# Graph attention layer over edges with node sums, residual and normalisation

A Trainium2 kernel in raw Bass, and a series of changes to it. Each change is traced through the code, then its result is given.

The kernel projects node rows into key, value and query tables in DRAM, then walks 100,000 edges in 196 groups of 512. On the windowed paths Pool gathers table rows into the `kv` ring, PE forms edge features and picks queries out of an 80-node window, DVE forms clipped head scores and weighs the values, and ACT takes the exponentials. PE sums each group's messages into one of two `ps_seg` banks, and DVE adds that bank into `acc_t` at a base loaded at run time. Finished blocks of up to 512 nodes are divided, added to `x_n`, normalised and stored, either while the loop still runs or after it; a `general` path serves inputs whose windows do not fit. Five engine programs run side by side, ordered against one another by semaphores, most of whose counts are written per group, per ring slot or per step.

## The inputs

The reference program's inputs, by name, type and shape:

~~~text
x: float32 [6250, 96]
src: int32 [100000]
dst: int32 [100000]
edge_attr_96: float32 [100000, 96]
L0_gnn_Wq: float32 [96, 96]
L0_gnn_bq: float32 [96]
L0_gnn_Wk: float32 [96, 96]
L0_gnn_bk: float32 [96]
L0_gnn_We: float32 [96, 96]
L0_gnn_be: float32 [96]
L0_gnn_Wv: float32 [96, 96]
L0_gnn_bv: float32 [96]
~~~

## The kernel

This version passes the check below. Parts that the changes do not touch are left out, as marked.

~~~python
import math
from contextlib import ExitStack
import numpy as np
import concourse.bass as bass
from concourse import mybir
F32 = mybir.dt.float32
BF16 = mybir.dt.bfloat16
I32 = mybir.dt.int32
U32 = mybir.dt.uint32
ALU = mybir.AluOpType
ACT = mybir.ActivationFunctionType
AX_X = mybir.AxisListType.X
P = 128
N_NODES, N_EDGES = 6250, 100000
HEADS, HEAD_DIM = 8, 12
DIM = HEADS * HEAD_DIM
SUMS = DIM + HEADS
EPS_Z, EPS_NORM, CLIP = 1e-6, 1e-5, 5.0
GROUP_TILES = 4
GROUP = GROUP_TILES * P
GROUPS = -(-N_EDGES // GROUP)
TILES = -(-N_EDGES // P)
EDGES_PADDED = GROUPS * GROUP
PAIRS = GROUPS // 2
QUAD = 4
QUADS = GROUPS // QUAD
WINDOW = 80
EARLY = 8
NODE_TILES = -(-N_NODES // P)
TABLE_TILES = NODE_TILES + 1
TABLE_ROWS = TABLE_TILES * P
STAGE = 10
STAGES = TABLE_TILES // STAGE
KVQ = 3 * DIM
X_PARTS = 10
X_PARTS_FROM, X_PARTS_EVERY = 2 * EARLY, 4
SPAN = 512
SPANS = -(-(N_NODES + 1) // SPAN)
ACC_NODES = SPANS * SPAN
FINAL_TILES = 4
STEP_NODES = FINAL_TILES * P
STEPS = -(-NODE_TILES // FINAL_TILES)
FINAL_RING = 3
KV_RING, EA_RING, REL_RING, QWIN_RING, PICK_RING, MSG_RING = 17, 2, 2, 8, 4, 3
GENERAL, WINDOWED, STREAMED = 0, 1, 2
IN_RANGE = "the least of node numbers below N_NODES, and of N_NODES where edges are padded"
FINISHED_AFTER = [math.ceil(GROUPS * math.sqrt((step + 1) * STEP_NODES / N_NODES)) + 1 for step in range(STEPS - 1)]
LAG_TRANSPOSE, LAG_DIVIDE, LAG_SQUARE, LAG_RSTD, LAG_NORMALISE = 3, 4, 5, 6, 7
STREAMED_STEPS = sum(after + LAG_NORMALISE < GROUPS for after in FINISHED_AFTER)
def tiles_of(group):
    return min(GROUP_TILES, TILES - group * GROUP_TILES)
def edges_in(tile):
    return min(P, N_EDGES - tile * P)
def steps_at(group, lag, streamed):
    return [s for s in range(STREAMED_STEPS) if FINISHED_AFTER[s] + lag == group] if streamed else []
def steps_left(streamed):
    return range(STREAMED_STEPS if streamed else 0, STEPS)
def tiles_in(step):
    return min(FINAL_TILES, NODE_TILES - step * FINAL_TILES)
def stores_of(step):
    first, n = step * FINAL_TILES, tiles_in(step)
    whole = min(n, N_NODES // P - first)
    return [(0, whole, P)] * (whole > 0) + [(whole, 1, N_NODES % P)] * (whole < n)
def stores_before(step):
    return sum(len(stores_of(s)) for s in range(step % FINAL_RING, step, FINAL_RING))
def build(nc, xT, x_rows, src_cols, dst_cols, dst_rows, eaT, weights, biases, ones, out):
    assert GROUPS % QUAD == 0 and TABLE_TILES % STAGE == 0 and STAGE % 2 == 0
    assert N_NODES + WINDOW <= ACC_NODES and N_NODES + P <= TABLE_ROWS + 1
    assert X_PARTS_FROM + X_PARTS * X_PARTS_EVERY < FINISHED_AFTER[0]
    assert EA_RING == REL_RING and WINDOW <= P
    assert EARLY < KV_RING and tiles_of(EARLY) == GROUP_TILES
    kv_table = nc.dram_tensor("kv_table", [TABLE_ROWS, 2 * DIM], F32).ap()
    q_table = nc.dram_tensor("q_table", [TABLE_ROWS, DIM], F32).ap()
    rel_rows_dram = nc.dram_tensor("rel_rows_dram", [GROUPS, GROUP], BF16).ap()
    base_dram = nc.dram_tensor("base_dram", [GROUPS], F32).ap()
    span_dram = nc.dram_tensor("span_dram", [GROUPS], F32).ap()
    with ExitStack() as ctx:
        def sb(name, shape, dt):
            return ctx.enter_context(nc.sbuf_tensor(name, shape, dt))
        def two_banks(name):
            return ctx.enter_context(nc.psum_tensor(name, [P, 2, 512], F32))
        def sem(name):
            return ctx.enter_context(nc.semaphore(name))
        iota_i = sb("iota_i", [P, SPAN], I32)
        iota = sb("iota", [P, SPAN], F32)
        part_i = sb("part_i", [P, 1], I32)
        neg_part = sb("neg_part", [P, 1], F32)
        ident = sb("ident", [P, P], F32)
        eps_norm = sb("eps_norm", [P, 1], F32)
        sqrt_eps = sb("sqrt_eps", [P, 1], F32)
        x_both = sb("x_both", [P, TABLE_ROWS], F32)
        x_t = x_both[0:DIM + 1, :]
        x_n = x_both[:, 0:TABLE_TILES * DIM].rearrange("p (t d) -> p t d", d=DIM)
        w_all = sb("w_all", [DIM + 1, 4 * DIM], F32)
        w_kvq, w_kv = w_all[:, 0:KVQ], w_all[:, 0:2 * DIM]
        w_q, w_e = w_all[:, 2 * DIM:KVQ], w_all[:, KVQ:4 * DIM]
        early_t = sb("early_t", [DIM + 1, 2, GROUP], F32)
        node_stage = sb("node_stage", [P, 2, STAGE, KVQ], F32)
        stage_row = node_stage[:].rearrange("p a t d -> p (a t d)")
        result_cols, msg_cols = 2 * FINAL_RING * FINAL_TILES * DIM, MSG_RING * GROUP_TILES * SUMS
        results = stage_row[:, 0:result_cols].rearrange(
            "p (b s t d) -> p b s t d", b=2, s=FINAL_RING, t=FINAL_TILES)
        msg = stage_row[:, result_cols:][:, 0:msg_cols].rearrange(
            "p (s t c) -> p s t c", s=MSG_RING, t=GROUP_TILES)
        pick = stage_row[:, result_cols + msg_cols:][:, 0:PICK_RING * GROUP_TILES * WINDOW].rearrange(
            "p (s t n) -> p s t n", s=PICK_RING, t=GROUP_TILES)
        h, y = results[:, 0], results[:, 1]
        src_idx = sb("src_idx", [P, GROUPS * GROUP_TILES], U32)
        dst_idx = sb("dst_idx", [P, GROUPS * GROUP_TILES], U32)
        dst_f = sb("dst_f", [P, GROUPS * GROUP_TILES], F32)
        rel_f = sb("rel_f", [P, GROUPS * GROUP_TILES], F32)
        base_all = sb("base_all", [P, GROUPS], F32)
        rows_i = sb("rows_i", [PAIRS, 2, GROUP], I32)
        rows_rel = sb("rows_rel", [PAIRS, 2, GROUP], BF16)
        row_min = sb("row_min", [PAIRS, 2], F32)
        row_max = sb("row_max", [PAIRS, 2], F32)
        row_span = sb("row_span", [PAIRS, 2], F32)
        span_row = sb("span_row", [1, GROUPS], F32)
        span_max = sb("span_max", [1, 1], F32)
        least_after = sb("least_after", [1, STREAMED_STEPS], F32)
        step_end = sb("step_end", [1, STREAMED_STEPS], F32)
        room = sb("room", [1, STREAMED_STEPS], F32)
        room_min = sb("room_min", [1, 1], F32)
        fits = sb("fits", [1, 1], F32)
        streams = sb("streams", [1, 1], F32)
        base_i = sb("base_i", [1, GROUPS], I32)
        path_i = sb("path_i", [1, 1], I32)
        kv = sb("kv", [P, KV_RING, GROUP_TILES, 2 * DIM], F32)
        ea = sb("ea", [DIM + 1, EA_RING, QUAD * GROUP], F32)
        rel_bc = sb("rel_bc", [WINDOW, REL_RING, QUAD * GROUP], BF16)
        q_win = sb("q_win", [WINDOW, QWIN_RING, DIM], F32)
        distance = sb("distance", [WINDOW, 2, GROUP], BF16)
        pick_t = sb("pick_t", [WINDOW, 3, GROUP], F32)
        kq = sb("kq", [P, 2, GROUP_TILES, DIM], F32)
        kqe = sb("kqe", [P, 2, GROUP_TILES, DIM], F32)
        clipped = sb("clipped", [P, 2, GROUP_TILES, HEADS], F32)
        acc_t = sb("acc_t", [SUMS, ACC_NODES], F32)
        rows_f = acc_t[0:PAIRS, 0:2 * GROUP].rearrange("p (j e) -> p j e", j=2)
        g_src = sb("g_src", [P, GROUP_TILES], U32)
        g_dst = sb("g_dst", [P, GROUP_TILES], U32)
        g_dst_f = sb("g_dst_f", [P, GROUP_TILES], F32)
        g_q = sb("g_q", [P, GROUP_TILES, DIM], F32)
        g_pick = kv[:, EARLY:].rearrange("p s t d -> p (s t d)")[:, 0:GROUP_TILES * SPAN].rearrange(
            "p (t n) -> p t n", t=GROUP_TILES)
        z_inv = sb("z_inv", [P, FINAL_RING, FINAL_TILES, HEADS], F32)
        z_eps = sb("z_eps", [P, FINAL_RING, FINAL_TILES, HEADS], F32)
        total = sb("total", [P, FINAL_RING, FINAL_TILES], F32)
        neg_mean = sb("neg_mean", [P, FINAL_RING, FINAL_TILES], F32)
        var = sb("var", [P, FINAL_RING, FINAL_TILES], F32)
        std = sb("std", [P, FINAL_RING, FINAL_TILES], F32)
        rstd = sb("rstd", [P, FINAL_RING, FINAL_TILES], F32)
        shift = sb("shift", [P, FINAL_RING, FINAL_TILES], F32)
        ps_table = [two_banks(name) for name in ("ps_e", "ps_q", "ps_seg", "ps_last")]
        ps_e, ps_q, ps_seg, (ps_node, ps_dve) = ([banks[:, 0, :], banks[:, 1, :]] for banks in ps_table)
        ps_early_kv, ps_early_t = ps_e + ps_seg, [ps_node, ps_dve]
        window_iota = ps_dve[:, 0:WINDOW]
        score = ps_dve[:, 2 * P:2 * P + 2 * GROUP_TILES * HEADS].rearrange(
            "p (b t h) -> p b t h", b=2, t=GROUP_TILES)
        l_x = [sem(f"l_x{i}") for i in range(STAGES)]
        l_w = sem("l_w")
        l_src_early = sem("l_src_early")
        l_src = sem("l_src")
        l_rows = sem("l_rows")
        l_dst = sem("l_dst")
        l_xn = sem("l_xn")
        c_xones = sem("c_xones")
        c_ones = sem("c_ones")
        c_iota = sem("c_iota")
        c_id0 = sem("c_id0")
        c_ident = sem("c_ident")
        c_float = sem("c_float")
        c_acc = sem("c_acc")
        c_window = sem("c_window")
        c_wq = sem("c_wq")
        t_mm = sem("t_mm")
        t_copy = sem("t_copy")
        d_table = [sem(f"d_table{i}") for i in range(2)]
        x_tr = sem("x_tr")
        x_copy = sem("x_copy")
        x_mm = sem("x_mm")
        x_kv = sem("x_kv")
        r_chain = sem("r_chain")
        r_store = sem("r_store")
        r_rel = sem("r_rel")
        r_load = sem("r_load")
        r_cols = sem("r_cols")
        r_ready = sem("r_ready")
        e_kv = [sem(f"e_kv{i}") for i in range(KV_RING)]
        e_ea = [sem(f"e_ea{i}") for i in range(EA_RING)]
        e_rel = [sem(f"e_rel{i}") for i in range(REL_RING)]
        e_qwin = [sem(f"e_qwin{i}") for i in range(QWIN_RING)]
        e_dist = sem("e_dist")
        e_pt = sem("e_pt")
        e_e = sem("e_e")
        e_q = sem("e_q")
        e_kq = sem("e_kq")
        e_kqe = sem("e_kqe")
        e_sum = sem("e_sum")
        e_clip = sem("e_clip")
        e_exp = sem("e_exp")
        e_msg = sem("e_msg")
        e_seg = sem("e_seg")
        e_acc = sem("e_acc")
        g_free = sem("g_free")
        g_idx = sem("g_idx")
        g_step = sem("g_step")
        g_gather = sem("g_gather")
        g_ea = sem("g_ea")
        g_e = sem("g_e")
        g_clip = sem("g_clip")
        g_exp = sem("g_exp")
        g_pk = sem("g_pk")
        g_seg = sem("g_seg")
        g_chain = sem("g_chain")
        g_acc = sem("g_acc")
        f_tr = sem("f_tr")
        f_z = sem("f_z")
        f_div = sem("f_div")
        f_hx = sem("f_hx")
        f_total = sem("f_total")
# ... lines 221 to 226 left out
        f_out = [sem(f"f_out{i}") for i in range(FINAL_RING)]
        early_cols = EARLY * GROUP_TILES
        kv_store = kv_table.rearrange("(t p) d -> p t d", p=P)
        q_store = q_table.rearrange("(t p) d -> p t d", p=P)
        def path_of(eng):
            eng.wait_ge(r_ready, 1)
            return eng.value_load(path_i[0:1, 0:1], min_val=GENERAL, max_val=STREAMED)
        def bases_of(engine, quad):
            return nc.values_load_multi_w_load_instructions(
                base_i[0:1, quad * QUAD:(quad + 1) * QUAD], engines=[engine], min_val=0, max_val=N_NODES,
                skip_runtime_bounds_check_because=IN_RANGE)[1]
        def all_tables_stored(eng):
            for i in range(2):
                eng.wait_ge(d_table[i], 32 * len(range(i, STAGES, 2)))
        def by_path(eng, path, windowed, general):
            with eng.If(path == STREAMED):
                windowed(True)
            with eng.Else():
                with eng.If(path == WINDOWED):
                    windowed(False)
                with eng.Else():
                    general()
        block = ctx.enter_context(nc.Block())
        @block.sync
        def _(sp):
# ... lines 252 to 275 left out
            def load_quad(quad):
                slot = quad % EA_RING
                if quad >= EA_RING:
                    sp.wait_ge(e_e, QUAD * (quad - EA_RING + 1))
                sp.dma_start(ea[0:DIM, slot, :], eaT[:, quad * QUAD * GROUP:(quad + 1) * QUAD * GROUP]
                             ).then_inc(e_ea[slot], 16)
                if quad >= EA_RING:
                    sp.wait_ge(e_dist, QUAD * (quad - EA_RING + 1))
                sp.dma_start(rel_bc[:, slot, :], rel_quads[quad:quad + 1, :].to_broadcast([WINDOW, QUAD * GROUP])
                             ).then_inc(e_rel[slot], 16)
            sp.wait_ge(r_rel, 16)
            for quad in range(EA_RING):
                load_quad(quad)
            path = path_of(sp)
            def load_windows(quad):
                for group, base in enumerate(bases_of(mybir.EngineType.SP, quad), quad * QUAD):
                    slot = group % QWIN_RING
                    if group >= QWIN_RING:
                        sp.wait_ge(e_q, group - QWIN_RING + 1)
                    sp.dma_start(q_win[:, slot, :], q_table[bass.ds(base, WINDOW), :]).then_inc(e_qwin[slot], 16)
            def store_result(step):
                slot = step % FINAL_RING
                sp.wait_ge(f_y, step + 1)
                for tile, n, rows in stores_of(step):
                    first = (step * FINAL_TILES + tile) * P
                    sp.dma_start(out[first:first + (n - 1) * P + rows, :].rearrange("(t p) d -> p t d", p=rows),
                                 y[0:rows, slot, tile:tile + n, :]).then_inc(f_out[slot], 16)
            def all_stored():
                for slot in range(FINAL_RING):
                    sp.wait_ge(f_out[slot], 16 * sum(len(stores_of(s)) for s in range(slot, STEPS, FINAL_RING)))
            def windowed(streamed):
# ... lines 307 to 310 left out
                for quad in range(QUADS):
                    if quad + EA_RING < QUADS:
                        load_quad(quad + EA_RING)
                    if quad + 2 < QUADS:
                        load_windows(quad + 2)
                    while (streamed and stored < STREAMED_STEPS
                           and FINISHED_AFTER[stored] + LAG_NORMALISE < QUAD * quad):
                        store_result(stored)
                        stored += 1
                for step in range(stored, STEPS):
                    store_result(step)
                all_stored()
            def general():
                for slot in range(EA_RING):
                    sp.wait_ge(e_ea[slot], 16)
                    sp.wait_ge(e_rel[slot], 16)
                with sp.Fori(0, GROUPS) as group:
                    sp.wait_ge(g_free, group + 1)
                    sp.dma_start(ea[0:DIM, 0, 0:GROUP], eaT[:, bass.ds(group * GROUP, GROUP)]).then_inc(g_ea, 16)
                for step in range(STEPS):
                    store_result(step)
                all_stored()
            by_path(sp, path, windowed, general)
        @block.gpsimd
        def _(pool):
            nc.gpsimd.memset(ident[:], 0.0).then_inc(c_id0, 1)
            pool.wait_ge(c_id0, 1)
            nc.gpsimd.affine_select(out=ident[:], in_=ident[:], compare_op=ALU.not_equal, fill=1.0, base=0,
                                    pattern=[[-1, P]], channel_multiplier=1).then_inc(c_ident, 1)
            nc.gpsimd.iota(iota_i[:], pattern=[[1, SPAN]], base=0, channel_multiplier=0).then_inc(c_iota, 1)
            nc.gpsimd.iota(part_i[:], pattern=[[1, 1]], base=0, channel_multiplier=1).then_inc(c_iota, 1)
            def gather(rows, table, group, t, semaphore):
                tile = group * GROUP_TILES + t
                n = edges_in(tile)
                pool.indirect_dma_start(rows[0:n, :], None, table,
                                        bass.IndirectOffsetOnAxis(ap=src_idx[0:n, tile:tile + 1], axis=0)
                                        ).then_inc(semaphore, 16)
            pool.wait_ge(l_src_early, 16)
            for group in range(EARLY):
                for t in range(GROUP_TILES):
                    gather(kv[:, group, t, 0:DIM], x_rows, group, t, e_kv[group])
            pool.wait_ge(l_src, 16)
            all_tables_stored(pool)
            path = path_of(pool)
            def windowed(streamed):
                for group in range(EARLY, GROUPS):
                    slot = group % KV_RING
                    if group >= KV_RING:
                        pool.wait_ge(e_msg, group - KV_RING + 1)
                    for t in range(tiles_of(group)):
                        gather(kv[:, slot, t, :], kv_table, group, t, e_kv[slot])
            def general():
                pool.wait_ge(l_dst, 16)
                pool.wait_ge(x_kv, 2 * EARLY)
                with pool.Fori(0, GROUPS) as group:
                    pool.wait_ge(g_free, group + 1)
                    cols = bass.ds(group * GROUP_TILES, GROUP_TILES)
                    nc.gpsimd.tensor_copy(g_src[:], src_idx[:, cols]).then_inc(g_idx, 1)
                    nc.gpsimd.tensor_copy(g_dst[:], dst_idx[:, cols]).then_inc(g_idx, 1)
                    pool.wait_ge(g_idx, group * 2 + 2)
                    pool.sem_inc(g_step, 1)
                    for t in range(GROUP_TILES):
                        pool.indirect_dma_start(
                            kv[:, 0, t, :], None, kv_table,
                            bass.IndirectOffsetOnAxis(ap=g_src[:, t:t + 1], axis=0)).then_inc(g_gather, 16)
                        pool.indirect_dma_start(
                            g_q[:, t, :], None, q_table,
                            bass.IndirectOffsetOnAxis(ap=g_dst[:, t:t + 1], axis=0)).then_inc(g_gather, 16)
            by_path(pool, path, windowed, general)
        @block.scalar
        def _(act):
            act.dma_start(rows_i[:], dst_rows).then_inc(l_rows, 16)
            act.dma_start(x_t[DIM:DIM + 1, :], ones[0:1, :]).then_inc(c_xones, 16)
            act.dma_start(dst_idx[:], dst_cols).then_inc(l_dst, 16)
            act.dma_start(early_t[DIM:DIM + 1, :, :], ones[0:1, 0:2 * GROUP]).then_inc(c_ones, 16)
            act.dma_start(ea[DIM:DIM + 1, :, :], ones[0:1, 0:EA_RING * QUAD * GROUP]).then_inc(c_ones, 16)
            for pair in range(TABLE_TILES // 2):
                stage, t = divmod(2 * pair, STAGE)
                if stage >= 2 and t == 0:
                    act.wait_ge(d_table[stage % 2], 32 * (stage // 2))
                act.wait_ge(t_mm, pair + 1)
                nc.scalar.copy(node_stage[:, stage % 2, t:t + 2, :], ps_table[pair % 4][:, :, 0:KVQ]
                               ).then_inc(t_copy, 1)
            def early_kv(group):
                for half in range(2):
                    act.wait_ge(x_mm, 2 * group + half + 1)
                    nc.scalar.copy(kv[:, group, 2 * half:2 * half + 2, :],
                                   ps_early_kv[(2 * group + half) % 4][:, 0:4 * DIM].rearrange(
                                       "p (t d) -> p t d", t=2)).then_inc(x_kv, 1)
            for group in range(EARLY):
                early_kv(group)
            act.wait_ge(c_float, 2)
            path = path_of(act)
            def load_x_by_node(part):
                tiles = slice(part * TABLE_TILES // X_PARTS, (part + 1) * TABLE_TILES // X_PARTS)
                act.dma_start(x_n[:, tiles, :], x_rows.rearrange("(t p) d -> p t d", p=P)[:, tiles, :]
                              ).then_inc(l_xn, 16)
            def make_pick_t(group):
                quad, j, n = group // QUAD, group % QUAD, tiles_of(group) * P
                slot, b = quad % REL_RING, group % 2
                if j == 0:
                    act.wait_ge(e_rel[slot], 16 * (quad // REL_RING + 1))
                if group >= 3:
                    act.wait_ge(e_q, group - 2)
# ... lines 415 to 419 left out
            def exponentials(group):
                n = tiles_of(group)
                act.wait_ge(e_clip, group + 1)
                nc.scalar.activation(msg[:, group % MSG_RING, 0:n, DIM:SUMS], clipped[:, group % 2, 0:n, :], ACT.Exp
                                     ).then_inc(e_exp, 1)
            def squares(step):
# ... lines 426 to 437 left out
            def normalise(step):
                s, n = step % FINAL_RING, tiles_in(step)
                act.wait_ge(f_shift, step + 1)
                for t in range(n):
                    last = nc.scalar.activation(y[:, s, t, :], h[:, s, t, :], ACT.Identity,
                                                bias=shift[:, s, t:t + 1], scale=rstd[:, s, t:t + 1])
                last.then_inc(f_y, 1)
            def finish_nodes(steps):
                for step in steps:
                    squares(step)
                    if step > steps[0]:
                        normalise(step - 1)
                normalise(steps[-1])
            def windowed(streamed):
                make_pick_t(0)
                make_pick_t(1)
                for group in range(GROUPS):
# ... lines 455 to 457 left out
                    part, between = divmod(group - X_PARTS_FROM, X_PARTS_EVERY)
                    if 0 <= part < X_PARTS and between == 0:
                        load_x_by_node(part)
                    for step in steps_at(group, LAG_SQUARE, streamed):
                        squares(step)
                    for step in steps_at(group, LAG_NORMALISE, streamed):
                        normalise(step)
                nc.scalar.activation(sqrt_eps[:], eps_norm[:], ACT.Sqrt)
                finish_nodes(steps_left(streamed))
            def general():
                for part in range(X_PARTS):
                    load_x_by_node(part)
                with act.Fori(0, GROUPS) as group:
                    act.wait_ge(g_clip, group + 1)
                    nc.scalar.activation(msg[:, 0, :, DIM:SUMS], clipped[:, 0], ACT.Exp).then_inc(g_exp, 1)
                finish_nodes(range(STEPS))
            by_path(act, path, windowed, general)
        @block.vector
        def _(dve):
# ... lines 477 to 501 left out
                                        axis=AX_X, op=ALU.min).then_inc(r_cols, 1)
            dve.wait_ge(r_cols, 4 + STREAMED_STEPS)
            nc.vector.tensor_scalar(fits[:], span_max[:], float(WINDOW), None, ALU.is_lt).then_inc(r_cols, 1)
            nc.vector.tensor_scalar(step_end[:], iota[0:1, 1:1 + STREAMED_STEPS], float(STEP_NODES), None, ALU.mult
                                    ).then_inc(r_cols, 1)
            dve.wait_ge(r_cols, 6 + STREAMED_STEPS)
            nc.vector.tensor_tensor(room[:], least_after[:], step_end[:], ALU.subtract).then_inc(r_cols, 1)
            dve.wait_ge(r_cols, 7 + STREAMED_STEPS)
            nc.vector.tensor_reduce(room_min[:], room[:], axis=AX_X, op=ALU.min).then_inc(r_cols, 1)
            dve.wait_ge(r_cols, 8 + STREAMED_STEPS)
            nc.vector.tensor_scalar(streams[:], room_min[:], 0.0, 1.0, ALU.is_ge, ALU.add).then_inc(r_cols, 1)
            dve.wait_ge(r_cols, 9 + STREAMED_STEPS)
            nc.vector.tensor_tensor(path_i[:], fits[:], streams[:], ALU.mult).then_inc(r_cols, 1)
            nc.vector.tensor_tensor(
                rel_f[:].rearrange("p (n t) -> p n t", t=GROUP_TILES),
                dst_f[:].rearrange("p (n t) -> p n t", t=GROUP_TILES),
                base_all[:].unsqueeze(2).to_broadcast([P, GROUPS, GROUP_TILES]), ALU.subtract).then_inc(r_cols, 1)
            dve.wait_ge(r_cols, 11 + STREAMED_STEPS)
            dve.sem_inc(r_ready, 1)
            dve.wait_ge(c_ones, 32)
            def early_copy(group):
                dve.wait_ge(x_tr, group + 1)
                if group >= 2:
                    dve.wait_ge(x_mm, 2 * (group - 2) + 2)
                nc.vector.tensor_copy(early_t[0:DIM, group % 2, :], ps_early_t[group % 2][0:DIM, :]
                                      ).then_inc(x_copy, 1)
            for group in range(EARLY):
                early_copy(group)
            dve.wait_ge(x_copy, EARLY)
            nc.vector.tensor_copy(window_iota, iota[:, 0:WINDOW]).then_inc(c_window, 1)
            dve.wait_ge(c_acc, 1)
            dve.wait_ge(c_window, 1)
            path = path_of(dve)
            def make_pick(group):
                n = tiles_of(group)
                if group >= PICK_RING:
                    dve.wait_ge(e_acc, group - PICK_RING + 1)
                rel = rel_f[:, group * GROUP_TILES:group * GROUP_TILES + n]
                nc.vector.tensor_tensor(pick[:, group % PICK_RING, 0:n, :],
                                        window_iota.unsqueeze(1).to_broadcast([P, n, WINDOW]),
                                        rel.unsqueeze(2).to_broadcast([P, n, WINDOW]), ALU.is_equal)
            def k_times_q(group):
                n, slot = tiles_of(group), group % KV_RING
                fetched = sum(tiles_of(g) for g in range(slot, group + 1, KV_RING))
                dve.wait_ge(e_kv[slot], 16 * fetched)
                if group < EARLY:
                    dve.wait_ge(x_kv, 2 * group + 2)
                dve.wait_ge(e_q, group + 1)
                nc.vector.tensor_tensor(kq[:, group % 2, 0:n, :], kv[:, slot, 0:n, 0:DIM],
                                        ps_q[group % 2][:, 0:n * DIM].rearrange("p (t d) -> p t d", t=n),
                                        ALU.mult).then_inc(e_kq, 1)
            def times_e(group):
                n = tiles_of(group)
                dve.wait_ge(e_kq, group + 1)
                nc.vector.tensor_tensor(kqe[:, group % 2, 0:n, :], kq[:, group % 2, 0:n, :],
                                        ps_e[group % 2][:, 0:n * DIM].rearrange("p (t d) -> p t d", t=n),
                                        ALU.mult).then_inc(e_kqe, 1)
            def sum_heads(group):
                n = tiles_of(group)
                dve.wait_ge(e_kqe, group + 1)
                nc.vector.tensor_reduce(score[:, group % 2, 0:n, :],
                                        kqe[:, group % 2, 0:n, :].rearrange("p t (h d) -> p t h d", h=HEADS),
                                        axis=AX_X, op=ALU.add).then_inc(e_sum, 1)
            def clip(group):
                n = tiles_of(group)
                dve.wait_ge(e_sum, group + 1)
                nc.vector.tensor_scalar(clipped[:, group % 2, 0:n, :], score[:, group % 2, 0:n, :],
                                        CLIP, -CLIP, ALU.min, ALU.max).then_inc(e_clip, 1)
            def weigh_v(group):
                n = tiles_of(group)
                dve.wait_ge(e_exp, group + 1)
                m = msg[:, group % MSG_RING, 0:n, :]
                nc.vector.tensor_tensor(
                    m[:, :, 0:DIM].rearrange("p t (h d) -> p t h d", h=HEADS),
                    kv[:, group % KV_RING, 0:n, DIM:2 * DIM].rearrange("p t (h d) -> p t h d", h=HEADS),
                    m[:, :, DIM:SUMS].unsqueeze(3).to_broadcast([P, n, HEADS, HEAD_DIM]), ALU.mult
                ).then_inc(e_msg, 1)
            bases = {}
            def accumulate(group):
                if group % QUAD == 0:
                    bases.update(enumerate(bases_of(mybir.EngineType.DVE, group // QUAD), group))
                if group + PICK_RING - 1 >= GROUPS:
                    dve.wait_ge(e_acc, group)
                dve.wait_ge(e_seg, group + 1)
                window = acc_t[:, bass.ds(bases[group], WINDOW)]
                nc.vector.tensor_tensor(window, window, ps_seg[group % 2][0:SUMS, 0:WINDOW], ALU.add
                                        ).then_inc(e_acc, 1)
            def heads(a):
                return a.rearrange("p t (h d) -> p t h d", h=HEADS)
            def divide(step):
                first, n, s = step * FINAL_TILES, tiles_in(step), step % FINAL_RING
                sums = ps_node[:, 0:n * SUMS].rearrange("p (t c) -> p t c", t=n)
                dve.wait_ge(f_tr, step + 1)
                nc.vector.tensor_scalar(z_eps[:, s, 0:n, :], sums[:, :, DIM:SUMS], EPS_Z, None, ALU.add
                                        ).then_inc(f_z, 1)
                dve.wait_ge(f_z, 2 * step + 1)
                nc.vector.reciprocal(z_inv[:, s, 0:n, :], z_eps[:, s, 0:n, :]).then_inc(f_z, 1)
                dve.wait_ge(f_z, 2 * step + 2)
                if step >= FINAL_RING:
                    dve.wait_ge(f_y, step - FINAL_RING + 1)
                nc.vector.tensor_tensor(heads(h[:, s, 0:n, :]), heads(sums[:, :, 0:DIM]),
                                        z_inv[:, s, 0:n, :].unsqueeze(3).to_broadcast([P, n, HEADS, HEAD_DIM]),
                                        ALU.mult).then_inc(f_div, 1)
                dve.wait_ge(f_div, step + 1)
                nc.vector.tensor_tensor(h[:, s, 0:n, :], h[:, s, 0:n, :], x_n[:, first:first + n, :], ALU.add
                                        ).then_inc(f_hx, 1)
                dve.wait_ge(f_hx, step + 1)
                nc.vector.tensor_reduce(total[:, s, 0:n], h[:, s, 0:n, :], axis=AX_X, op=ALU.add
                                        ).then_inc(f_total, 1)
            def rescale(step):
                n, s = tiles_in(step), step % FINAL_RING
                dve.wait_ge(f_std, step + 1)
                nc.vector.reciprocal(rstd[:, s, 0:n], std[:, s, 0:n]).then_inc(f_rstd, 1)
                dve.wait_ge(f_rstd, step + 1)
                nc.vector.tensor_tensor(shift[:, s, 0:n], neg_mean[:, s, 0:n], rstd[:, s, 0:n], ALU.mult
                                        ).then_inc(f_shift, 1)
            def finish_nodes(steps):
                dve.wait_ge(l_xn, 16 * X_PARTS)
                for step in steps:
                    divide(step)
                    if step > steps[0]:
                        rescale(step - 1)
                rescale(steps[-1])
            def windowed(streamed):
                all_tables_stored(dve)
                make_pick(0)
                for group in range(GROUPS + 2):
# ... lines 629 to 642 left out
                    if group < GROUPS:
                        clip(group)
                    if streamed and group == FINISHED_AFTER[0]:
                        dve.wait_ge(l_xn, 16 * X_PARTS)
                    for step in steps_at(group, LAG_DIVIDE, streamed):
                        divide(step)
                    for step in steps_at(group, LAG_RSTD, streamed):
                        rescale(step)
                finish_nodes(steps_left(streamed))
            def general():
                all_tables_stored(dve)
                dve.wait_ge(x_kv, 2 * EARLY)
                dve.sem_inc(g_free, 1)
                per_group = 6 + SPANS
                with dve.Fori(0, GROUPS) as group:
                    done = [0]
                    def then(instruction):
                        done[0] += 1
                        instruction.then_inc(g_chain, 1)
                        dve.wait_ge(g_chain, group * per_group + done[0])
                    cols = bass.ds(group * GROUP_TILES, GROUP_TILES)
                    then(nc.vector.tensor_copy(g_dst_f[:], dst_f[:, cols]))
                    dve.wait_ge(g_gather, group * (32 * GROUP_TILES) + 32 * GROUP_TILES)
                    then(nc.vector.tensor_tensor(kq[:, 0], g_q[:], kv[:, 0, :, 0:DIM], ALU.mult))
                    dve.wait_ge(g_e, group + 1)
                    then(nc.vector.tensor_tensor(kqe[:, 0], kq[:, 0], ps_e[0][:, 0:GROUP_TILES * DIM].rearrange(
                        "p (t d) -> p t d", t=GROUP_TILES), ALU.mult))
                    then(nc.vector.tensor_reduce(score[:, 0], heads(kqe[:, 0]), axis=AX_X, op=ALU.add))
                    then(nc.vector.tensor_scalar(clipped[:, 0], score[:, 0], CLIP, -CLIP, ALU.min, ALU.max))
                    dve.sem_inc(g_clip, 1)
                    dve.wait_ge(g_exp, group + 1)
                    m = msg[:, 0]
                    then(nc.vector.tensor_tensor(
                        heads(m[:, :, 0:DIM]), heads(kv[:, 0, :, DIM:2 * DIM]),
                        m[:, :, DIM:SUMS].unsqueeze(3).to_broadcast([P, GROUP_TILES, HEADS, HEAD_DIM]), ALU.mult))
                    for span in range(SPANS):
                        for t in range(GROUP_TILES):
                            last = nc.vector.tensor_scalar(g_pick[:, t, :], iota[:], float(span * SPAN),
                                                           g_dst_f[:, t:t + 1], ALU.add, ALU.is_equal)
                        last.then_inc(g_pk, 1)
                        dve.wait_ge(g_seg, group * SPANS + (span + 1))
                        nodes = acc_t[:, span * SPAN:(span + 1) * SPAN]
                        then(nc.vector.tensor_tensor(nodes, nodes, ps_seg[0][0:SUMS, :], ALU.add))
                    dve.sem_inc(g_free, 1)
                dve.sem_inc(g_acc, 1)
                finish_nodes(range(STEPS))
            by_path(dve, path, windowed, general)
        @block.tensor
        def _(pe):
            pe.wait_ge(c_xones, 16)
            pe.wait_ge(c_wq, 1)
            for tile in range(TABLE_TILES):
                pair, half = divmod(tile, 2)
                if tile % STAGE == 0:
                    pe.wait_ge(l_x[tile // STAGE], 16)
                if half == 0 and pair >= 4:
                    pe.wait_ge(t_copy, pair - 3)
                last = nc.tensor.matmul(ps_table[pair % 4][:, half, 0:KVQ], x_t[:, tile * P:(tile + 1) * P], w_kvq,
# ... lines 701 to 704 left out
            def early_transpose(group):
                pe.wait_ge(e_kv[group], 16 * GROUP_TILES)
                if group >= 2:
                    pe.wait_ge(x_copy, group - 1)
                for t in range(GROUP_TILES):
                    last = nc.tensor.transpose(ps_early_t[group % 2][0:DIM, t * P:(t + 1) * P],
                                               kv[:, group, t, 0:DIM], ident[:])
                last.then_inc(x_tr, 1)
            def early_products(group):
                pe.wait_ge(x_copy, group + 1)
                for half in range(2):
                    if 2 * group + half >= 4:
# ... lines 717 to 723 left out
            pe.wait_ge(t_copy, TABLE_TILES // 2)
            for group in range(EARLY + 1):
                if group < EARLY:
                    early_transpose(group)
                if group >= 1:
                    early_products(group - 1)
            pe.wait_ge(x_kv, 2 * EARLY)
            pe.wait_ge(c_ones, 32)
            path = path_of(pe)
            def quad_loaded(quad):
                pe.wait_ge(e_ea[quad % EA_RING], 16 * (quad // EA_RING + 1))
            def edge_features(group):
                quad, j = group // QUAD, group % QUAD
                if group >= 2:
                    pe.wait_ge(e_kqe, group - 1)
                for t in range(tiles_of(group)):
                    at = j * GROUP + t * P
                    if t == 1:
                        pe.wait_ge(e_qwin[group % QWIN_RING], 16 * (group // QWIN_RING + 1))
                    last = nc.tensor.matmul(ps_e[group % 2][:, t * DIM:(t + 1) * DIM], ea[:, quad % EA_RING, at:at + P],
                                            w_e, start=True, stop=True)
                last.then_inc(e_e, 1)
            def edge_queries(group):
                slot = group % QWIN_RING
                pe.wait_ge(e_pt, group + 1)
                for t in range(tiles_of(group)):
                    if t == 1 and group % QUAD == QUAD - 1 and group // QUAD + 1 < QUADS:
                        quad_loaded(group // QUAD + 1)
                    last = nc.tensor.matmul(ps_q[group % 2][:, t * DIM:(t + 1) * DIM],
                                            pick_t[:, group % 3, t * P:(t + 1) * P], q_win[:, slot, :],
                                            start=True, stop=True)
                last.then_inc(e_q, 1)
            def segment_sums(group):
                n = tiles_of(group)
                pe.wait_ge(e_msg, group + 1)
                for t in range(n):
                    last = nc.tensor.matmul(ps_seg[group % 2][0:SUMS, 0:WINDOW], msg[:, group % MSG_RING, t, :],
                                            pick[:, group % PICK_RING, t, :], start=(t == 0), stop=(t == n - 1))
                last.then_inc(e_seg, 1)
            def sums_by_node(step):
# ... lines 764 to 770 left out
            def windowed(streamed):
# ... lines 772 to 774 left out
                for group in range(GROUPS + 1):
# ... lines 776 to 778 left out
                    if group >= 1:
                        segment_sums(group - 1)
                    for step in steps_at(group, LAG_TRANSPOSE, streamed):
                        pe.wait_ge(e_acc, FINISHED_AFTER[step] + 1)
                        sums_by_node(step)
                pe.wait_ge(e_acc, GROUPS)
                for step in steps_left(streamed):
                    sums_by_node(step)
            def general():
                with pe.Fori(0, GROUPS) as group:
                    pe.wait_ge(g_ea, group * 16 + 16)
                    for t in range(GROUP_TILES):
                        last = nc.tensor.matmul(ps_e[0][:, t * DIM:(t + 1) * DIM], ea[:, 0, t * P:(t + 1) * P],
                                                w_e, start=True, stop=True)
                    last.then_inc(g_e, 1)
                    for span in range(SPANS):
                        pe.wait_ge(g_pk, group * SPANS + (span + 1))
                        for t in range(GROUP_TILES):
                            last = nc.tensor.matmul(ps_seg[0][0:SUMS, :], msg[:, 0, t, :], g_pick[:, t, :],
                                                    start=(t == 0), stop=(t == GROUP_TILES - 1))
                        last.then_inc(g_seg, 1)
                pe.wait_ge(g_acc, 1)
                for step in range(STEPS):
                    sums_by_node(step)
            by_path(pe, path, windowed, general)
def kernel(x, src, dst, edge_attr_96, L0_gnn_Wq, L0_gnn_bq, L0_gnn_Wk, L0_gnn_bk, L0_gnn_We, L0_gnn_be,
# ... lines 805 to 828 left out
    ap = {n: nc.dram_tensor(n, a.shape, mybir.dt.from_np(a.dtype), kind="ExternalInput").ap()
          for n, a in arrays.items()}
    out = nc.dram_tensor("out", [N_NODES, DIM], F32, kind="ExternalOutput").ap()
# ... lines 832 to 836 left out
~~~

## The check

Each version is built for the chip and then run in the instruction-level simulator with its race detector on. The run must end, and the outputs must be finite and agree with the reference within bounds. A version can fail by a data race (a PSUM bank conflict among them), a semaphore race, a deadlock, NaN or inf, wrong values, a read of memory that it has not written, or a refusal by the build. The simulator fills memory that was never written with NaN and refuses most reads of bytes that still belong to an earlier tile.

## Change 1, to the kernel above

This one passes the check and is taken as given; a later change starts from it.

~~~diff
--- before.py
+++ after.py
@@ -136,6 +136,7 @@
         clipped = sb("clipped", [P, 2, GROUP_TILES, HEADS], F32)
         acc_t = sb("acc_t", [SUMS, ACC_NODES], F32)
         rows_f = acc_t[0:PAIRS, 0:2 * GROUP].rearrange("p (j e) -> p j e", j=2)
+        spacer = sb("spacer", [P, 2 * P], F32)
         g_src = sb("g_src", [P, GROUP_TILES], U32)
         g_dst = sb("g_dst", [P, GROUP_TILES], U32)
         g_dst_f = sb("g_dst_f", [P, GROUP_TILES], F32)
@@ -189,6 +190,7 @@
         e_ea = [sem(f"e_ea{i}") for i in range(EA_RING)]
         e_rel = [sem(f"e_rel{i}") for i in range(REL_RING)]
         e_qwin = [sem(f"e_qwin{i}") for i in range(QWIN_RING)]
+        e_space = sem("e_space")
         e_dist = sem("e_dist")
         e_pt = sem("e_pt")
         e_e = sem("e_e")
@@ -345,10 +347,15 @@
                 pool.indirect_dma_start(rows[0:n, :], None, table,
                                         bass.IndirectOffsetOnAxis(ap=src_idx[0:n, tile:tile + 1], axis=0)
                                         ).then_inc(semaphore, 16)
+            def space(number):
+                if number:
+                    pool.wait_ge(e_space, number)
+                nc.gpsimd.memset(spacer[:], 0.0).then_inc(e_space, 1)
             pool.wait_ge(l_src_early, 16)
             for group in range(EARLY):
                 for t in range(GROUP_TILES):
                     gather(kv[:, group, t, 0:DIM], x_rows, group, t, e_kv[group])
+                    space(group * GROUP_TILES + t)
             pool.wait_ge(l_src, 16)
             all_tables_stored(pool)
             path = path_of(pool)
@@ -359,6 +366,7 @@
                         pool.wait_ge(e_msg, group - KV_RING + 1)
                     for t in range(tiles_of(group)):
                         gather(kv[:, slot, t, :], kv_table, group, t, e_kv[slot])
+                        space(group * GROUP_TILES + t)
             def general():
                 pool.wait_ge(l_dst, 16)
                 pool.wait_ge(x_kv, 2 * EARLY)
~~~

## Change 2, to the kernel above

~~~diff
--- before.py
+++ after.py
@@ -580,8 +580,6 @@
             def accumulate(group):
                 if group % QUAD == 0:
                     bases.update(enumerate(bases_of(mybir.EngineType.DVE, group // QUAD), group))
-                if group + PICK_RING - 1 >= GROUPS:
-                    dve.wait_ge(e_acc, group)
                 dve.wait_ge(e_seg, group + 1)
                 window = acc_t[:, bass.ds(bases[group], WINDOW)]
                 nc.vector.tensor_tensor(window, window, ps_seg[group % 2][0:SUMS, 0:WINDOW], ALU.add
~~~

The change removes from `accumulate` the wait on `e_acc` that applied to the last `PICK_RING - 1` groups. Two things are to be checked: whether each addition into `acc_t` in those groups still starts after the previous group's addition to an overlapping window has completed, and whether `segment_sums` still writes `ps_seg[group % 2]` only after the addition that read that bank.

The deleted line served groups 193, 194 and 195, asking `e_acc` for `group`, which means the previous addition is complete. `make_pick` also waits on `e_acc`, for `group - PICK_RING + 1`; its last call, for group 195, asks for 192 and so vouches only for additions 0 to 191. In front of addition 195 stands `dve.wait_ge(e_seg, group + 1)`. That count comes from `segment_sums(195)`, which waited for `e_msg` at 196, the end of `weigh_v(195)`. The chain vouches for the weighing, not for addition 194.

Addition 194 takes `ps_seg[0]` and writes its window of `acc_t`; addition 195 takes `ps_seg[1]` and reads its own. Both windows are 80 columns at run-time bases and can share columns. The Trainium skill's VectorE page says the DRAIN does not make a same-engine read-after-write safe, so addition 195 races with the write of 194.

Bank reuse is held on PE by `pe.wait_ge(e_msg, group + 1)`, which the diff leaves alone; the fault lies in `acc_t`.

Verdict: it fails with a data race.

Result: the version failed with a data race.

~~~text
RaceCondition: Single-core race (core 0)
READ(acc_t) without proper synchronization with prior op WRITE(acc_t) which is DVE instruction #1489, but this READ is only synchronized with DVE instructions through #1488.
Prior Instruction I-16414 : DVE TensorTensor out=[dt.float32@acc_t_set:R[DVE_tmp_16417][[6656, 104], [1, 80]]] in=[dt.float32@acc_t_set:R[DVE_tmp_16417][[6656, 104], [1, 80]], dt.float32@ps_seg_set:[[1024, 104], [1, 80]]] op=AluOpType.add  update:S[e_acc]++1
Current Instruction I-16420 : DVE TensorTensor out=[dt.float32@acc_t_set:R[DVE_tmp_16423][[6656, 104], [1, 80]]] in=[dt.float32@acc_t_set:R[DVE_tmp_16423][[6656, 104], [1, 80]], dt.float32@ps_seg_set+512:[[1024, 104], [1, 80]]] op=AluOpType.add  update:S[e_acc]++1
~~~

## Change 3, to the kernel above

~~~diff
--- before.py
+++ after.py
@@ -41,11 +41,13 @@
 STEP_NODES = FINAL_TILES * P
 STEPS = -(-NODE_TILES // FINAL_TILES)
 FINAL_RING = 3
-KV_RING, EA_RING, REL_RING, QWIN_RING, PICK_RING, MSG_RING = 17, 2, 2, 8, 4, 3
+KV_RING, EA_RING, REL_RING, QWIN_RING, PICK_RING, MSG_RING = 16, 2, 2, 8, 4, 4
+QE_RING, SEG_RING = 3, 3
 GENERAL, WINDOWED, STREAMED = 0, 1, 2
 IN_RANGE = "the least of node numbers below N_NODES, and of N_NODES where edges are padded"
 FINISHED_AFTER = [math.ceil(GROUPS * math.sqrt((step + 1) * STEP_NODES / N_NODES)) + 1 for step in range(STEPS - 1)]
-LAG_TRANSPOSE, LAG_DIVIDE, LAG_SQUARE, LAG_RSTD, LAG_NORMALISE = 3, 4, 5, 6, 7
+TURNED, WEIGHED, SUMMED, ADDED = 2, 3, 5, 6
+LAG_TRANSPOSE, LAG_DIVIDE, LAG_SQUARE, LAG_RSTD, LAG_NORMALISE = 8, 9, 10, 11, 12
 STREAMED_STEPS = sum(after + LAG_NORMALISE < GROUPS for after in FINISHED_AFTER)
 def tiles_of(group):
     return min(GROUP_TILES, TILES - group * GROUP_TILES)
~~~

The change sets `KV_RING` to 16 and `MSG_RING` to 4, lengthens the five `LAG_` constants by five groups, and defines `QE_RING`, `SEG_RING` and four stage constants. Two things are to be checked: whether `kv` and the `msg` and `pick` views of `node_stage` stay in bounds and correctly guarded at these ring sizes, and whether all engines agree on the streamed steps under the new lags and `STREAMED_STEPS`.

Pool waits for `e_msg` at `group - KV_RING + 1`, so group 16's gathers into slot 0 wait for `weigh_v(0)`, that slot's last reader. `k_times_q` computes `fetched` from the same constant: group 195 sits in slot 3 and waits for 16 * 50 = 800, which 12 * 4 + 2 gathers supply. `g_pick` needs 2,048 of the 6,144 elements in `kv[:, EARLY:]`. In `stage_row` results, `msg` and `pick` take 2,304 + 1,664 + 1,280 = 5,248 of 5,760 columns. A `msg` slot is rewritten after four groups instead of three; PE matmuls complete in program order, so whatever places a rewrite behind `segment_sums(group - 3)` also places it behind `segment_sums(group - 4)`. `PICK_RING` stays 4.

`FINISHED_AFTER` holds 179 at step 9 and 188 at step 10. Since 179 + 12 < 196 and 188 + 12 is not, `STREAMED_STEPS` is 10. PE, DVE and ACT select steps through `steps_at` and `steps_left`, and SP bounds its stores by the same constant. The five lags remain one group apart, so each handover between them keeps its distance, and the first stage still waits for `e_acc` at `FINISHED_AFTER[step] + 1`.

Verdict: it passes the check.

Result: the version passed the check.

## Change 4, to the kernel above

~~~diff
--- before.py
+++ after.py
@@ -527,7 +527,6 @@
                                       ).then_inc(x_copy, 1)
             for group in range(EARLY):
                 early_copy(group)
-            dve.wait_ge(x_copy, EARLY)
             nc.vector.tensor_copy(window_iota, iota[:, 0:WINDOW]).then_inc(c_window, 1)
             dve.wait_ge(c_acc, 1)
             dve.wait_ge(c_window, 1)
@@ -580,8 +579,6 @@
             def accumulate(group):
                 if group % QUAD == 0:
                     bases.update(enumerate(bases_of(mybir.EngineType.DVE, group // QUAD), group))
-                if group + PICK_RING - 1 >= GROUPS:
-                    dve.wait_ge(e_acc, group)
                 dve.wait_ge(e_seg, group + 1)
                 window = acc_t[:, bass.ds(bases[group], WINDOW)]
                 nc.vector.tensor_tensor(window, window, ps_seg[group % 2][0:SUMS, 0:WINDOW], ALU.add
~~~

The change removes the wait on `x_copy` before the copy into `window_iota`, and the wait on `e_acc` in `accumulate` for the last `PICK_RING - 1` groups. Two things are to be checked: whether the write of `window_iota` into `ps_dve` is ordered after the last `early_copy` read of that bank, and whether successive additions to overlapping windows of `acc_t` remain ordered in those groups.

`ps_early_t` is `[ps_node, ps_dve]`, so `early_copy(7)` reads `ps_dve`. `window_iota` is `ps_dve[:, 0:WINDOW]`, and its copy from `iota` is now the next DVE instruction. `early_copy(7)` itself waits for `x_tr` at 8 and `x_mm` at 12. Behind `x_tr`, `early_transpose(7)` waited for `x_copy` at 6; behind `x_mm`, `early_products(5)` also waited for 6. Copies 0 to 5 are thus known complete, while the deleted line asked for all 8. The write of `window_iota` is unordered against the read of `ps_dve` by copy 7. The Trainium skill's VectorE page says an operation that is not held starts before the earlier one has drained, so queue order does not prove completion.

The second deletion is a fault as well. `make_pick(195)` asks `e_acc` for only 192, and addition 195 then waits on `e_seg`, whose chain reaches back to `weigh_v(195)`, not to addition 194. Those additions run in `windowed`, after the `window_iota` write, so the race on `ps_dve` is met first.

Verdict: it fails with a data race.

Result: the version failed with a data race.

~~~text
RaceCondition: Single-core race (core 0)
WRITE(ps_last) without proper synchronization with prior op READ(ps_last) which is DVE instruction #40, but this WRITE is only synchronized with DVE instructions through #38.
Prior Instruction I-12074 : DVE TensorCopy wait:S[x_mm]>=12 out=[dt.float32@early_t_set+512:[[1024, 96], [1, 512]]] in=[dt.float32@ps_last_set+512:[[1024, 96], [1, 512]]]  update:S[x_copy]++1
Current Instruction I-12075 : DVE TensorCopy out=[dt.float32@ps_last_set+512:[[1024, 128], [1, 80]]] in=[dt.float32@iota_set:[[512, 128], [1, 80]]]  update:S[c_window]++1
~~~

## Change 5, to the kernel above

~~~diff
--- before.py
+++ after.py
@@ -41,11 +41,13 @@
 STEP_NODES = FINAL_TILES * P
 STEPS = -(-NODE_TILES // FINAL_TILES)
 FINAL_RING = 3
-KV_RING, EA_RING, REL_RING, QWIN_RING, PICK_RING, MSG_RING = 17, 2, 2, 8, 4, 3
+KV_RING, EA_RING, REL_RING, QWIN_RING, PICK_RING, MSG_RING = 16, 2, 2, 8, 4, 4
+QE_RING = 3
 GENERAL, WINDOWED, STREAMED = 0, 1, 2
 IN_RANGE = "the least of node numbers below N_NODES, and of N_NODES where edges are padded"
 FINISHED_AFTER = [math.ceil(GROUPS * math.sqrt((step + 1) * STEP_NODES / N_NODES)) + 1 for step in range(STEPS - 1)]
-LAG_TRANSPOSE, LAG_DIVIDE, LAG_SQUARE, LAG_RSTD, LAG_NORMALISE = 3, 4, 5, 6, 7
+TURNED, WEIGHED, SUMMED, ADDED = 2, 3, 5, 5
+LAG_TRANSPOSE, LAG_DIVIDE, LAG_SQUARE, LAG_RSTD, LAG_NORMALISE = 7, 8, 9, 10, 11
 STREAMED_STEPS = sum(after + LAG_NORMALISE < GROUPS for after in FINISHED_AFTER)
 def tiles_of(group):
     return min(GROUP_TILES, TILES - group * GROUP_TILES)
@@ -68,6 +70,7 @@
     assert N_NODES + WINDOW <= ACC_NODES and N_NODES + P <= TABLE_ROWS + 1
     assert X_PARTS_FROM + X_PARTS * X_PARTS_EVERY < FINISHED_AFTER[0]
     assert EA_RING == REL_RING and WINDOW <= P
+    assert PICK_RING > ADDED - WEIGHED and MSG_RING >= ADDED - TURNED and QE_RING > TURNED
     assert EARLY < KV_RING and tiles_of(EARLY) == GROUP_TILES
     kv_table = nc.dram_tensor("kv_table", [TABLE_ROWS, 2 * DIM], F32).ap()
     q_table = nc.dram_tensor("q_table", [TABLE_ROWS, DIM], F32).ap()
~~~

The change sets `KV_RING` to 16 and `MSG_RING` to 4, lengthens the five `LAG_` constants by four groups, and defines `QE_RING` and four stage constants with an assert over them. Two things are to be checked: whether the asserts hold and `kv`, `msg` and `pick` stay in bounds and guarded at these ring sizes, and whether all engines agree on the streamed steps under the new lags.

The new assert reads 4 > 5 - 3, 4 >= 5 - 2 and 3 > 2, and `EARLY < KV_RING` is 8 < 16, so all hold. Group 16's gathers go to `kv` slot 0 after `e_msg` reaches 1, when `weigh_v(0)` has read it. The count in `k_times_q` follows `KV_RING` too, ending at 16 * 50 = 800 for group 195 in slot 3. From slot 8 on lie 6,144 elements for the 2,048 of `g_pick`. `msg` grows to 1,664 columns, and 2,304 + 1,664 + 1,280 = 5,248 stays under the 5,760 of `stage_row`. Its slots now rest four groups; PE matmuls complete in program order, so a write ordered behind `segment_sums(group - 3)` is behind `segment_sums(group - 4)` also. `pick` keeps its ring of 4.

With `LAG_NORMALISE` at 11, step 9 gives 179 + 11 = 190 < 196 and step 10 gives 199, so `STREAMED_STEPS` is 10. `steps_at`, `steps_left` and SP's store bound all read that constant. Lags 7 to 11 stay one group apart, so each stage after the first follows its producer at an unchanged distance, and the first still waits for `e_acc` at `FINISHED_AFTER[step] + 1`.

Verdict: it passes the check.

Result: the version passed the check.

## Change 6, on top of change 1

~~~diff
--- before.py
+++ after.py
@@ -355,7 +355,6 @@
             for group in range(EARLY):
                 for t in range(GROUP_TILES):
                     gather(kv[:, group, t, 0:DIM], x_rows, group, t, e_kv[group])
-                    space(group * GROUP_TILES + t)
             pool.wait_ge(l_src, 16)
             all_tables_stored(pool)
             path = path_of(pool)
~~~

The change removes the `space` call after each gather in the early loop and keeps the one in Pool's `windowed`. Two things are to be checked: whether the first `space` call in `windowed` waits for an `e_space` count that earlier memsets supply, and whether the early gathers into `kv` are ordered by `l_src_early` and `e_kv` without those memsets.

Pool's `windowed` begins at group `EARLY`, so its first call is `space(8 * GROUP_TILES + 0)`, number 32. `if number:` is true and Pool executes `pool.wait_ge(e_space, number)` for 32. `e_space` is raised by the memset on the next line of `space`, and with the early calls removed no memset has been issued: the count is 0. The memset that would make it 1 stands behind this wait in Pool's own program, so Pool never passes.

One gather of group 8 was issued before the wait, so `e_kv[8]` reaches 16. `k_times_q(8)` has `fetched` equal to 4 and waits for 64, which stops the DVE. `clip(8)` depends on it through `e_kq`, `e_kqe` and `e_sum`, so ACT's `exponentials(8)` never sees `e_clip` at 9. `weigh_v(7)` stands behind `k_times_q(8)` on the DVE and never raises `e_msg`, so PE cannot pass `segment_sums(7)`, and SP stops in `load_quad`, which waits for PE's `e_e`.

The early gathers stand: they follow `l_src_early` at 16, and four of them bring `e_kv[group]` to the 64 that `early_transpose` asks for. The machine stops on `e_space`.

Verdict: it deadlocks.

Result: the version deadlocked.

~~~text
DeadlockException: Deadlock detected!
simulate(): machine quiescent with 45 timeline(s) still parked — deadlock:
  core 0 I-12013: parked on SemWait { wait: SyncWait { sync_type: semaphore, id: 171, ant_name: Some("e_clip"), wait_mode: sem_ge_imm, wait_value: Some(9), wait_reg: None }, receive_overhead_ns: 8 }
  core 0 I-12015: parked on DeviceAcquire { device: Engine { engine: Activation, component: WAIT_STAGE }, role: OTHER, parts: DeviceParts { mask: 65535, mode: 0 } }
  core 0 I-12017: parked on DeviceAcquire { device: Engine { engine: Activation, component: WAIT_STAGE }, role: OTHER, parts: DeviceParts { mask: 65535, mode: 0 } }
  core 0 I-12019: parked on DeviceAcquire { device: Engine { engine: Activation, component: WAIT_STAGE }, role: OTHER, parts: DeviceParts { mask: 65535, mode: 0 } }
[cut]
~~~
